# A change to a kernel

A Trainium2 kernel in raw Bass. Each change is traced through the code before it is run; then its result is given, and at the end why.

## The inputs

From the reference program:

~~~python
kernel_name = 'mk_decoder_preln_d1_seqx_r4_0616a1'
~~~

The reference program's inputs, by name, type and shape:

~~~text
x: float32 [32, 128, 512]
ctx_2048: float32 [32, 128, 512]
L0_attn_Wq: float32 [512, 512]
L0_attn_Wk: float32 [512, 512]
L0_attn_Wv: float32 [512, 512]
L0_attn_Wo: float32 [512, 512]
L0_attn_lq1: float32 [16]
L0_attn_lk1: float32 [16]
L0_attn_lq2: float32 [16]
L0_attn_lk2: float32 [16]
L0_xattn_Wq: float32 [128, 128]
L0_xattn_bq: float32 [128]
L0_xattn_Wk: float32 [128, 128]
L0_xattn_bk: float32 [128]
L0_xattn_Wv: float32 [128, 128]
L0_xattn_bv: float32 [128]
L0_xattn_Wo: float32 [128, 128]
L0_xattn_bo: float32 [128]
L0_ffn_gate_w: float32 [512, 32]
L0_ffn_w_gate: float32 [32, 512, 352]
L0_ffn_w_up: float32 [32, 512, 352]
L0_ffn_w_down: float32 [32, 352, 512]
L0_ffn_sw_gate: float32 [512, 704]
L0_ffn_sw_up: float32 [512, 704]
L0_ffn_sw_down: float32 [704, 512]
~~~

## The kernel

This version passes the check below. Parts that the changes do not touch are left out, as marked.

~~~python
import itertools
import math
import numpy as np
import concourse.bass as bass
from concourse import mybir
from contextlib import ExitStack
NB = 32
BLK = 256
NBLK = 127
ROOM = 4096
NROW = 32 * ROOM
LAMBDA_INIT = 0.8 - 0.6 * math.exp(-0.3 * 12)
BIG = 3.0e38
C_ID, C_TRI, C_ONE, C_SEL, C_COS, C_SIN, C_MSK, C_AB, C_BI = 0, 128, 256, 384, 512, 1024, 1536, 1664, 1667
C_BA = C_BI + 1
C_END = C_BA + 32
C_N = C_END + 1
# ... lines 18 to 24 stand in the diff
NTOK = NB * 128
FAR = 1.0e6
f32, f32r, bf16, i32 = mybir.dt.float32, mybir.dt.float32r, mybir.dt.bfloat16, mybir.dt.int32
ALU, ACT, AX = mybir.AluOpType, mybir.ActivationFunctionType, mybir.AxisListType
def drain(g):
    for _ in g:
        pass
def rest(n):
    for _ in range(n):
# ... lines 34 to 40 stand in the diff
        do("tops", m)
        if u == 0:
            do("load_x", b + 3)
            do("evict_v", b)
            do("copy_o", b - 2)
            do("wo", b - 2)
        if u == 1:
            do("q", b + 1)
        if u == 2:
            do("k", b + 1)
        if u == 3:
            do("v", b + 1)
        do("exps", m)
        do("weigh", m - 1)
        do("values", m - 2)
        do("turned", m - 1)
        do("copy_aw", m - 1)
        do("scaled", m - 2)
        if u == 0:
            do("turn_x", b + 1)
            do("copy_x", b + 1)
        if u == 1:
            do("add_x", b - 2)
            do("store_x", b - 2)
            do("square", b - 1)
        if u == 2:
            do("evict_q", b + 1)
            do("mean_square", b - 1)
            do("rms", b - 1)
            do("stats", b + 2)
        if u == 3:
            do("evict_k", b + 1)
# ... lines 73 to 142 stand in the diff
         [("s", n, s, NBLK + 2 + s) for n in range(PRE, NB) for s in range(2)])
N = len(ITEMS)
class Counts:
    def __init__(self):
        self.last = {}
        self.load, self.turn, self.out, self.row = {}, {}, {}, {}
        self.loaded, self.turned_by, self.outs = [], [], []
        y, rows, self.y = 0, 0, {}
        for n, (kind, a, i, k) in enumerate(ITEMS):
            self.last[k] = n
            if i == 0:
                self.loaded.append(n)
            self.load[n] = len(self.loaded) - 1
            if kind == "m" or i == 0:
                self.turned_by.append(n)
            self.turn[n] = len(self.turned_by) - 1
# ... lines 159 to 171 left out
        self.sums = []
        for a in range(PRE, NB):
            self.sums.append(a)
            if a - PRE < PRE:
                self.sums.append(a - PRE)
        self.sum = {a: c for c, a in enumerate(self.sums)}
    def load_free(self, f):
        n = self.loaded[f - NX]
        if ITEMS[n][0] == "s":
            return self.turn[n] + 1, 0
        return self.turn[n + 1] + 1, self.row[n + 1] + 1
# ... lines 183 to 251 left out
p_bo p_xT p_q p_k p_v p_s p_aw p_pv p_oT p_wo p_r p_vx p_tp p_nt p_at p_av p_su p_rc p_wx p_x3 p_g p_rk
p_cnt p_acr p_pl p_x p_gu p_h p_y
a_le a_xT a_qA a_vA a_e a_awT a_sq a_oT a_nt a_nm a_ng a_rc a_hi a_vh a_px a_ox a_x3 a_sg a_xt a_si a_ht a_sp
v_idb v_one v_lam v_bo v_pad v_na v_nx v_n3 v_xn v_qB v_kT v_nm v_nb v_cc v_aw v_o v_ms v_on v_x1 v_t
v_top v_r16 v_on2 v_x2 v_rt v_m v_si v_tab v_pl v_wr v_xt v_h v_ht v_y v_sp v_sum v_end
l_mh l_z l_vh l_pad l_na l_nx l_n3 l_tt l_ms l_lo l_tk""".split()
def build(nc, I, out):
    top = ExitStack()
    with top:
        def sb(stack, name, shape, dt=f32):
            return stack.enter_context(nc.sbuf_tensor(name, shape, dt))
        S = {n: top.enter_context(nc.semaphore("s_" + n)) for n in SIGNALS}
        XS = nc.dram_tensor("xs_sorted", (NROW, 512), f32, kind="Internal").ap()
        XE = nc.dram_tensor("xs_beside", (NROW, RE), f32, kind="Internal").ap()
        ps = top.enter_context(nc.psum_tensor("ps", [128, 8 * 512], f32))
        def bank(i, a=0, b=512):
            return ps[:, i * 512 + a:i * 512 + b]
        X1 = nc.dram_tensor("x_attended", (NB, 128, 512), f32, kind="Internal").ap()
        XN = nc.dram_tensor("x_normed", (NB, 128, 512), f32, kind="Internal").ap()
        AC = [nc.dram_tensor("sum_%d" % q, (NTOK + 128, 512), f32, kind="Internal").ap() for q in range(2)]
        KQ = nc.dram_tensor("kq_parts", (2, 2, 2, 128, 512), f32, kind="Internal").ap()
        CST = sb(top, "CST", [128, C_N])
        ident = CST[:, C_ID:C_ID + 128]
        mh = sb(top, "mh", [128, 16])
        zt = sb(top, "zt", [128, 1024])
        SI = sb(top, "SI", [128, NB, 8], i32)
        SV = sb(top, "SV", [128, 32])
        RM = sb(top, "RM", [128, 2, 32])
# ... lines 280 to 284 left out
        ox = sb(ax, "ox", [128, 512])
        rc = sb(ax, "rc", [128, 16, 32])
        on2 = sb(ax, "on2", [128, 2, 2, 512])
        x3 = sb(ax, "x3", [128, 2, 512])
# ... lines 289 to 291 left out
        XB = sb(ax, "XB", [128, NXB, 512])
# ... lines 293 to 332 left out
        xm = sb(ax, "xm", [128, 512])
        sX = sb(ax, "sX", [128, 2])
        sY = sb(ax, "sY", [128, 2])
# ... lines 336 to 341 left out
        R16 = sb(ax, "R16", [128, 2, 16])
        bo = sb(ax, "bo", [128, 1])
        G = sb(ax, "G", [128, 10])
# ... lines 345 to 347 left out
        LM = sb(ax, "LM", [128, 34])
# ... lines 349 to 385 left out
        block = top.enter_context(nc.Block())
        @block.tensor
        def _(pe):
            def turn(src, bk):
                for c in range(4):
                    m = pe.transpose(bank(bk, 128 * c, 128 * c + 128), src(c), ident)
                return m
# ... lines 393 to 397 left out
            def scores(m):
                b, u = divmod(m, 4)
# ... lines 400 to 419 left out
            def turn_x(b):
                pe.wait_ge(S["v_xn"], b + 1)
                bank0("a_xT", b + 1)
                turn(lambda c: xn[:, 128 * c:128 * c + 128], 0).then_inc(S["p_xT"], 1)
# ... lines 424 to 445 left out
            def turned(m):
                pe.wait_ge(S["v_aw"], m + 1)
                bank0("a_awT", m + 1)
                turn(lambda c: aw[:, c, :], 0).then_inc(S["p_aw"], 1)
            def values(m):
                b, u = divmod(m, 4)
# ... lines 452 to 463 left out
            def turn_o(b):
# ... lines 465 to 467 left out
                turn(lambda c: on[:, 128 * c:128 * c + 128], 0).then_inc(S["p_oT"], 1)
# ... lines 469 to 480 left out
            def top(n):
                b, r = divmod(n, 16)
# ... lines 483 to 491 left out
            def maxima(b, hh):
                g = 2 * b + hh
# ... lines 494 to 498 left out
            def score(n):
                g, r = divmod(n, 8)
# ... lines 501 to 511 left out
            def apply(g, sc):
                b, hh = divmod(g, 2)
# ... lines 514 to 520 left out
                for j in range(4):
                    e = pe.matmul(ps[32 * j:32 * j + 32, 7 * 512:8 * 512], vh[:, b % 2, sc, 4 * hh + j, :],
# ... lines 523 to 525 left out
            def last(b, hh):
                apply(2 * b + hh, 3)
            def rotate(b, kq, pm):
                if kq == 0:
                    pe.wait_ge(S["d_c%d" % (b % 2)], 16 * (b // 2 + 1))
                else:
                    pe.wait_ge(S["a_nm"], b + 1)
                bank0("v_t", 4 * b + 2 * kq + pm + 1)
                pe.matmul(bank(0), WX[:, 2 * kq + pm, :], xm[:, :] if kq else cx[:, b % 2, :], start=True, stop=True
                          ).then_inc(S["p_r"], 1)
            def keys_of(b, i):
                bank0("a_vh", 2 * b + i + 1)
                for j in range(2):
                    e = pe.matmul(bank(0, 256 * j, 256 * j + 256), cx[:, b % 2, 256 * i + 128 * j:256 * i + 128 * j + 128],
                                  WV[:, :], start=True, stop=True)
                e.then_inc(S["p_vx"], 1)
            def sums(b, hh):
# ... lines 543 to 552 stand in the diff
                bank0("v_on2", g + 1)
                turn(lambda c: rc[:, 4 * c:4 * c + 4, :], 0).then_inc(S["p_rc"], 1)
            def join(b):
                pe.wait_ge(S["v_on2"], 2 * b + 2)
                bank0("v_x2", b + 1)
                for hh in range(2):
                    e = pe.matmul(bank(0), WO[:, hh, :], on2[:, b % 2, hh, :], start=(hh == 0), stop=(hh == 1))
                e.then_inc(S["p_wx"], 1)
            def turn_g(b):
                pe.wait_ge(S["a_ng"], b + 1)
                bank0("a_x3", b + 1)
                turn(lambda c: x3[:, b % 2, c:512:4], 0).then_inc(S["p_x3"], 1)
            def gate(b):
                pe.wait_ge(S["a_x3"], b + 1)
                bank0("v_rt", 15 * b + 2)
# ... lines 568 to 570 left out
            def rank(b):
                pe.wait_ge(S["v_m"], b + 1)
                if b == 0:
                    pe.wait_ge(S["v_pad"], 1)
                bank0("v_rt", 15 * b + 13)
                pe.matmul(bank(0, 0, 32), CST[:, C_TRI:C_TRI + 128], M[:, :], start=True, stop=False)
                pe.matmul(bank(0, 0, 32), CST[:, C_ONE:C_ONE + 128], RM[:, b % 2, :],
                          start=False, stop=True).then_inc(S["p_rk"], 1)
            def cross_step(name, b, *at):
                steps = {"top": top, "score": score, "maxima": maxima, "last": last, "rotate": rotate,
                         "keys_of": keys_of, "sums": sums, "shares": shares, "join": join, "turn_g": turn_g, "gate": gate,
                         "rank": rank}
                if name in steps and 0 <= b < (16 * NB if name in ("score", "top") else NB):
                    steps[name](b, *at)
            pe.wait_ge(S["d_cst"], 16)
            pe.wait_ge(S["d_w"], 192)
# ... lines 587 to 593 stand in the diff
            cross_part(cross_step)
            pe.wait_ge(S["v_end"], 1)
            pe.wait_ge(S["a_px"], 16 * NB)
            def three(out_, lh, rh, first, last):
                pe.matmul(out_, lh(0), rh(0), start=first, stop=False)
                pe.matmul(out_, lh(0), rh(1), start=False, stop=False)
                return pe.matmul(out_, lh(1), rh(0), start=False, stop=last)
            def s1(n):
                kind, a, i, k = ITEMS[n]
                if kind == "s" and i == 1:
                    return
                t, f = C.turn[n], C.load[n]
                q = t % 2
                rows = XI[:, f % NX, i, :]
# ... lines 608 to 614 left out
            def s2(n):
                kind, a, i, k = ITEMS[n]
                q, xq = n % 2, C.turn[n] % 2
                pe.wait_ge(S["v_xt"], C.turn[n] + 1)
# ... lines 619 to 651 left out
            def table():
                pe.wait_ge(S["v_xt"], 1)
                pe.matmul(bank(0, 0, 32), CST[:, C_ONE:C_ONE + 128], RM[:, NB % 2, :],
# ... lines 655 to 659 left out
            def places():
                pe.wait_ge(S["v_pl"], 2)
                pe.wait_ge(S["v_xt"], 2)
                pe.matmul(bank(1, 0, 256), CST[:, C_ONE:C_ONE + 128], dg[:, :, :],
# ... lines 664 to 669 left out
        def _(act):
# ... lines 671 to 675 left out
            def evict_q(b):
# ... lines 677 to 679 left out
                act.activation(qA[:, b % 2, :, :], bank(5), ACT.Copy, scale=CST[:, C_AB:C_AB + 1]).then_inc(S["a_qA"], 1)
# ... lines 681 to 685 left out
            def exps(m):
# ... lines 687 to 690 left out
                sums = ps[:, 512 * (1 + 2 * d):512 * (3 + 2 * d)].rearrange("p (h k) -> p h k", k=128)
                for h in range(8):
                    e = act.activation(PA[:, d, h, :], sums[:, h, :], ACT.Exp, bias=nb4[:, d, h:h + 1], scale=0.25,
# ... lines 694 to 715 left out
                    {"copy_x": copy_x, "evict_q": evict_q, "evict_v": evict_v, "square": square, "copy_o": copy_o}[name](n)
            def maxima(b, hh):
                g = 2 * b + hh
                act.wait_ge(S["p_nt"], g + 1)
                if g:
                    act.wait_ge(S["d_nt"], 32 * g)
                else:
                    act.wait_ge(S["d_w"], 192)
                act.activation(NT[:, :], ps[0:4, 0:512], ACT.Copy).then_inc(S["a_nt"], 1)
            def score(n):
                act.wait_ge(S["p_at"], n + 1)
                if n >= 4:
                    act.wait_ge(S["p_av"], (n - 4) // 2 + 1)
                act.activation(PX[:, n % 4, :, :], ps[:, 5 * 512:7 * 512], ACT.Exp, scale=0.25).then_inc(S["a_px"], 1)
            def norm_m(b):
# ... lines 731 to 737 stand in the diff
                act.wait_ge(S["l_n3"], 3 * b + 3)
# ... lines 739 to 745 stand in the diff
                if b >= 2:
                    act.wait_ge(S["d_hl%d" % kq], 16 * (b - 1))
                act.activation(HI[:, b % 2, kq, :], T1[:, kq, 0, :], ACT.Copy).then_inc(S["a_hi"], 1)
            def keys_of(b, i):
                act.wait_ge(S["p_vx"], 2 * b + i + 1)
                if b == 0:
                    act.wait_ge(S["l_vh"], 2)
                if b >= 2:
                    act.wait_ge(S["p_av"], 8 * (b - 1))
                act.activation(vh[:, b % 2, 2 * i:2 * i + 2, :, 0:16].rearrange("p s h d -> p (s h) d"),
                               bank(0).rearrange("p (s h) -> p s h", h=32)[:, :, 0:16],
                               ACT.Copy).then_inc(S["a_vh"], 1)
            def copy_v(b, hh):
                g = 2 * b + hh
                act.wait_ge(S["p_av"], 4 * g + 4)
                if g:
                    act.wait_ge(S["v_on2"], g)
                act.activation(ox[:, :], bank(7), ACT.Copy).then_inc(S["a_ox"], 1)
            def expand(b, hh):
                g = 2 * b + hh
                act.wait_ge(S["v_r16"], g + 1)
                if g:
                    act.wait_ge(S["p_rc"], g)
                act.activation(rc[:, :, :], R16[:, hh, :].unsqueeze(2).broadcast_to([128, 16, 32]), ACT.Copy
                               ).then_inc(S["a_rc"], 1)
            def turn_g(b):
                act.wait_ge(S["p_x3"], b + 1)
# ... lines 773 to 789 stand in the diff
            def split(k):
                q = k % 2
                act.wait_ge(S["d_wt%d" % q], 64 * (k // 2 + 1))
                if k >= 2:
                    act.wait_ge(S["p_gu"], C.last[k - 2] + 1)
                for w in range(2):
                    for c in range(0, 4, 2):
                        act.activation(WG[q][:, 0, w, c:c + 2, :], WL[:, q, w, c:c + 2, :],
                                       ACT.Copy).then_inc(S["a_sp"], 1)
                        yield
                        yield
                if k >= 2:
                    act.wait_ge(S["p_y"], C.last[k - 2] + 1)
                for r, c0, c1 in ((128, 0, 2), (96, 2, 3)):
                    act.activation(WD[q][0:r, 0, c0:c1, :], DL[0:r, q, c0:c1, :], ACT.Copy).then_inc(S["a_sp"], 1)
                    yield
                    yield
            def s1(n):
# ... lines 808 to 810 left out
                t = C.turn[n]
# ... lines 812 to 829 left out
            def s4(n):
                kind, a, i, k = ITEMS[n]
                if n in C.out and kind == "s":
                    o = C.out[n]
                    act.wait_ge(S["v_y"], C.y[n])
                    act.dma_start(AC[1][128 * a:128 * a + 128, :], YO[:, o % NO, :]).then_inc(S["d_e%d" % o], 16)
            second_part(none, split, none, s1, s2, s3, s4, none, none)
        @block.vector
        def _(dve):
            def statistics(src, which, first, b):
                s, m = st6[:, which, :], mv[:, which, :]
                dve.bn_stats(s, src).then_inc(S[first], 1)
                dve.wait_ge(S[first], 2 * b + 1)
                dve.bn_aggr(m, s).then_inc(S[first], 1)
            def normed(src, dst, stats, last, final, b):
                dve.wait_ge(S[last], 3 * b + 3)
                dve.tensor_scalar(dst, src, stats[:, 0:1], stats[:, 1:2], ALU.subtract, ALU.mult).then_inc(S[final], 1)
            def stats(b):
                dve.wait_ge(S["d_x%d" % (b % NXB)], 16 * (b // NXB + 1))
                if b:
                    dve.wait_ge(S["v_xn"], b)
                statistics(XB[:, b % NXB, :], 0, "v_na", b)
            def norm_x(b):
                if b:
                    dve.wait_ge(S["p_xT"], b)
                normed(XB[:, b % NXB, :], xn[:, :], sA, "l_na", "v_xn", b)
            def tops(m):
# ... lines 857 to 860 left out
                sums = ps[:, 512 * (1 + 2 * d):512 * (3 + 2 * d)].rearrange("p (h k) -> p h k", k=128)
                dve.tensor_reduce(nm[:, :], sums, AX.X, ALU.max, negate=True).then_inc(S["v_nm"], 1)
# ... lines 863 to 866 left out
            def evict_q(b):
# ... lines 868 to 870 left out
                dve.tensor_scalar(qB[:, b % 2, :, :], bank(5), CST[:, C_AB + 1:C_AB + 2], None,
# ... lines 872 to 877 left out
            def weigh(m):
# ... lines 879 to 881 left out
                dve.reciprocal(RS[:, u, :], s2).then_inc(S["v_cc"], 1)
                dve.reciprocal(R1[:, u, :], s1).then_inc(S["v_cc"], 1)
# ... lines 884 to 896 left out
            def scaled(m):
                b, u = divmod(m, 4)
# ... lines 899 to 908 left out
            def mean_square(b):
# ... lines 910 to 912 left out
                dve.tensor_reduce(MS[:, :], SQ[:, :, :], AX.X, ALU.add).then_inc(S["v_ms"], 1)
# ... lines 914 to 917 left out
            def add_x(b):
                x = XB[:, b % NXB, :]
                dve.wait_ge(S["p_wo"], b + 1)
                dve.tensor_tensor(x, bank(6), x, ALU.add).then_inc(S["v_x1"], 1)
            def self_step(name, n):
                if name in ("tops", "weigh", "scaled"):
                    if 0 <= n < 4 * NB:
                        {"tops": tops, "weigh": weigh, "scaled": scaled}[name](n)
                elif name in ("stats", "norm_x", "evict_q", "evict_k", "mean_square", "norm_o", "add_x") and 0 <= n < NB:
                    {"stats": stats, "norm_x": norm_x, "evict_q": evict_q, "evict_k": evict_k,
                     "mean_square": mean_square, "norm_o": norm_o, "add_x": add_x}[name](n)
            def top(n):
                b, r = divmod(n, 16)
                g, p, qc = n // 8, r // 4 % 2, r % 4
                dve.wait_ge(S["p_tp"], n + 1)
                if r % 8 == 0 and g >= 2:
                    dve.wait_ge(S["p_nt"], g - 1)
                bk = 1 + 2 * (n % 2)
# ... lines 936 to 943 stand in the diff
            def stats_g(b):
# ... lines 945 to 951 stand in the diff
                if pm == 0 and b:
                    dve.wait_ge(S["l_lo"], 2 * b + kq - 1)
                dve.scalar_tensor_tensor(out=T1[:, kq, pm, :], in0=bank(0), scalar=BX[:, w:w + 1],
# ... lines 955 to 968 stand in the diff
            def gate(b):
                r0 = 15 * b
# ... lines 971 to 990 stand in the diff
                dve.match_replace(LM2[:, :], m8[:, :], LM[:, :], -BIG).then_inc(S["v_rt"], 1)
                dve.wait_ge(S["v_rt"], r0 + 9)
                if b:
                    dve.wait_ge(S["p_rk"], b)
                dve.tensor_scalar(M[:, :], LM2[:, 0:32], -BIG, None, ALU.is_equal).then_inc(S["v_m"], 1)
                dve.wait_ge(S["v_m"], b + 1)
                dve.tensor_tensor(RM[:, 1 - d, :], RM[:, d, :], M[:, :], ALU.add)
            def weights(b):
                d, r0 = b % 2, 15 * b
                dve.wait_ge(S["a_sg"], b + 1)
                dve.tensor_scalar(SG[:, :], SG[:, :], 1.0, None, ALU.add).then_inc(S["v_rt"], 1)
                dve.wait_ge(S["v_rt"], r0 + 10)
                dve.reciprocal(SG[:, :], SG[:, :]).then_inc(S["v_rt"], 1)
                dve.wait_ge(S["v_rt"], r0 + 11)
# ... lines 1005 to 1007 left out
                dve.reciprocal(SM[:, :], SM[:, :]).then_inc(S["v_si"], 1)
                dve.wait_ge(S["v_si"], 3 * b + 2)
                if b >= 2:
                    dve.wait_ge(S["d_sc%d" % d], 192 * (b // 2))
                dve.tensor_scalar(e3[:, d, X_SG:X_SG + 32], SG[:, :], SM[:, 0:1], None, ALU.mult).then_inc(S["v_rt"], 1)
            def rank(b):
                d, r0 = b % 2, 15 * b
                dve.wait_ge(S["p_rk"], b + 1)
                dve.tensor_tensor(SV[:, :], bank(0, 0, 32), CST[:, C_BA:C_BA + 32],
                                  ALU.add).then_inc(S["v_rt"], 1)
                dve.wait_ge(S["v_rt"], r0 + 13)
                dve.tensor_tensor(e3[:, d, X_SV:X_SV + 32], SV[:, :], M[:, :], ALU.mult).then_inc(S["v_rt"], 1)
                dve.tensor_scalar(e3[:, d, X_TOK:X_TOK + 1], CST[:, C_BI:C_BI + 1], float(128 * b), None, ALU.add)
                dve.wait_ge(S["v_rt"], r0 + 14)
                dve.max(S8[:, :], e3[:, d, X_SV:X_SV + 32]).then_inc(S["v_rt"], 1)
                dve.wait_ge(S["v_rt"], r0 + 15)
# ... lines 1024 to 1030 stand in the diff
            dve.tensor_copy(idb[:, :], ident).then_inc(S["v_idb"], 1)
            dve.tensor_copy(mkb[:, :, :], CST[:, C_MSK:C_MSK + 128].unsqueeze(1).broadcast_to([128, 4, 128])
                            ).then_inc(S["v_idb"], 1)
            dve.tensor_copy(NT[:, :].rearrange("p (r k) -> p r k", k=128),
                            CST[0:4, C_ONE:C_ONE + 128].unsqueeze(1).broadcast_to([4, 4, 128])).then_inc(S["v_one"], 1)
            dve.wait_ge(S["d_w"], 192)
            dve.tensor_tensor(lm[:, :, :], LQ[:, 0:4:2, :], LQ[:, 1:4:2, :], ALU.mult).then_inc(S["v_lam"], 1)
            dve.wait_ge(S["v_lam"], 1)
            dve.tensor_reduce(ls[:, :], lm[:, :, :], AX.X, ALU.add).then_inc(S["v_lam"], 1)
            dve.wait_ge(S["a_le"], 1)
            dve.tensor_tensor(neglam[:, :], le[:, 1:2], le[:, 0:1], ALU.subtract).then_inc(S["v_lam"], 1)
            dve.wait_ge(S["v_lam"], 3)
            dve.tensor_scalar(neglam[:, :], neglam[:, :], -LAMBDA_INIT, None, ALU.add).then_inc(S["v_lam"], 1)
            dve.memset(G[:, :], BIG)
            dve.memset(LM[:, :], BIG)
# ... lines 1046 to 1052 stand in the diff
            dve.wait_ge(S["a_px"], 16 * NB)
            dve.wait_ge(S["l_n3"], 3 * NB)
            for q in range(2):
                dve.wait_ge(S["d_sc%d" % q], 192 * NB // 2)
                dve.wait_ge(S["d_xs%d" % q], 16 * NB // 2)
                dve.wait_ge(S["d_xn%d" % q], 16 * NB // 2)
            dve.memset(jk[:, :, :], 0.0).then_inc(S["v_end"], 1)
            def split(k):
                q = k % 2
                m = 0
                for w in range(2):
                    for c in range(0, 4, 2):
                        yield
                        m += 1
                        dve.wait_ge(S["a_sp"], 6 * k + m)
# ... lines 1068 to 1077 left out
            def s1(n):
# ... lines 1079 to 1081 left out
                t, f = C.turn[n], C.load[n]
# ... lines 1083 to 1141 left out
            def table():
# ... lines 1143 to 1158 left out
                dve.tensor_scalar(er[:, 3:4], CST[:, C_BI:C_BI + 1], cu[:, 1, 31:32], FAR, ALU.is_ge,
                                  ALU.mult).then_inc(S["v_tab"], 1)
                dve.tensor_scalar(er[:, 2:3], CST[:, C_BI:C_BI + 1], 1.0, cu[:, 1, 31:32], ALU.add,
# ... lines 1162 to 1164 left out
                for q, (b0, b1) in enumerate(((cu[:, 1, :], CST[:, C_ONE:C_ONE + 32]), (cu[:, 1, :], nbf[:, :]),
# ... lines 1166 to 1190 left out
            def places():
                dve.wait_ge(S["p_pl"], 1)
                for i in range(2):
                    if i:
                        dve.wait_ge(S["v_pl"], 5)
                    dve.tensor_scalar(pl[:, 0, :], bank(1, 0, 128), CST[:, C_BI:C_BI + 1], float(128 * i), ALU.add,
# ... lines 1197 to 1204 left out
        def _(pool):
# ... lines 1206 to 1228 left out
            def stats_m(b):
                if b:
                    pool.wait_ge(S["a_nm"], b)
                power(b, 1, sX, "v_nx", "l_nx")
            def stats_g(b):
                if b:
                    pool.wait_ge(S["a_ng"], b)
                power(b, 2, sY, "v_n3", "l_n3")
            def total(b, kq):
                pool.wait_ge(S["v_t"], 4 * b + 2 * kq + 2)
                pool.tensor_tensor(T1[:, kq, 0, :], T1[:, kq, 0, :], T1[:, kq, 1, :], ALU.add).then_inc(S["l_tt"], 1)
            def low(b, kq):
# ... lines 1241 to 1246 left out
            def spread(b, k):
# ... lines 1248 to 1250 left out
                    pool.wait_ge(S["a_ng"], b + 1)
                    if b == 0:
                        pool.wait_ge(S["d_z"], 16 * NZ)
                        pool.wait_ge(S["l_pad"], 1)
                for rows, beside in ((XS, x3), (XE, e3)):
                    pool.indirect_dma_start(
                        out=rows[:, :], out_offset=bass.IndirectOffsetOnAxis(ap=SI[:, b, k:k + 1], axis=0),
                        in_=beside[:, d, :], in_offset=None).then_inc(S["d_sc%d" % d], 16)
            def cross_step(name, b, *at):
                steps = {"stats_m": stats_m, "stats_g": stats_g, "total": total, "low": low, "spread": spread}
                if name in steps and 0 <= b < (16 * NB if name in ("score", "top") else NB):
                    steps[name](b, *at)
            pool.memset(mh[:, :], -0.5).then_inc(S["l_mh"], 1)
            pool.memset(zt[:, :], 0.0).then_inc(S["l_z"], 1)
            pool.memset(vh[:, :, :, :, :], 0.0).then_inc(S["l_vh"], 1)
# ... lines 1266 to 1272 stand in the diff
            pool.wait_ge(S["v_end"], 1)
            def s1(n):
                kind, a, i, k = ITEMS[n]
                if kind == "s":
                    return
                r, f = C.row[n], C.load[n]
                tok, end = EI[:, f % NX, i, X_TOK:X_TOK + 1], CST[:, C_END:C_END + 1]
                pool.wait_ge(S["v_wr"], r + 1)
                if r:
                    pool.wait_ge(S["l_tk"], 3 * r)
                pool.tensor_scalar(tg[:, 0:1], WR[:, r % 4:r % 4 + 1], 0.0, None, ALU.is_gt).then_inc(S["l_tk"], 1)
                pool.tensor_tensor(tg[:, 1:2], tok, end, ALU.subtract).then_inc(S["l_tk"], 1)
                pool.wait_ge(S["l_tk"], 3 * r + 2)
                pool.tensor_scalar(TI[:, r % 8:r % 8 + 1], tg[:, 0:1], tg[:, 1:2], end, ALU.mult,
                                   ALU.add).then_inc(S["l_tk"], 1)
            def added(n):
# ... lines 1289 to 1298 left out
                pool.indirect_dma_start(
                    out=AC[r % 2][:, :], out_offset=bass.IndirectOffsetOnAxis(ap=TI[:, r % 8:r % 8 + 1], axis=0),
                    in_=YO[:, o % NO, :], in_offset=None, compute_op=ALU.add).then_inc(S["d_o%d" % (o % NO)], 16)
            def load_sum(c):
                if c >= len(C.sums):
# ... lines 1304 to 1306 left out
                a = C.sums[c]
                for q in range(2):
                    pool.dma_start(CB[:, c % NC, q, :], AC[q][128 * a:128 * a + 128, :]
# ... lines 1310 to 1326 left out
        def _(sp):
            def load_x(b):
                if b >= NXB:
                    sp.wait_ge(S["d_st%d" % (b % NXB)], 16 * (b // NXB))
                sp.dma_start(XB[:, b % NXB, :], I["x"][b, :, :]).then_inc(S["d_x%d" % (b % NXB)], 16)
            def store_x(b):
                sp.wait_ge(S["v_x1"], b + 1)
                sp.dma_start(X1[b, :, :], XB[:, b % NXB, :]).then_inc(S["d_st%d" % (b % NXB)], 16)
# ... lines 1335 to 1337 left out
                if name == "store_x" and 0 <= n < NB:
                    store_x(n)
                if name == "load_x" and n == 4:
                    zeros()
            def zeros():
                sp.wait_ge(S["l_z"], 1)
                for z in zrows:
                    sp.dma_start(z, zt[:, :]).then_inc(S["d_z"], 16)
                for e in range(32):
                    sp.dma_start(XE[ROOM * e:ROOM * e + BLK, :].rearrange("(p i) d -> p (i d)", i=2), zt[:, 0:2 * RE]
                                 ).then_inc(S["d_z"], 16)
                for i in range(NB // 2):
                    sp.dma_start(AC[1][256 * i:256 * i + 256, :].rearrange("(p i) d -> p (i d)", i=2), zt[:, 0:1024]
                                 ).then_inc(S["d_z"], 16)
# ... lines 1352 to 1359 stand in the diff
                    sp.wait_ge(S["d_xs%d" % (b % 2)], 16 * ((b - NXB) // 2 + 1))
                sp.dma_start(XB[:, q, :], X1[b, :, :]).then_inc(S["d_x%d" % q], 16)
            def load_c(b):
                if b >= 2:
                    sp.wait_ge(S["p_vx"], 2 * (b - 1))
                    sp.wait_ge(S["p_r"], 4 * (b - 2) + 2)
                sp.dma_start(cx[:, b % 2, :], I["ctx"][b, :, :]).then_inc(S["d_c%d" % (b % 2)], 16)
            def maxima(b, hh):
                sp.wait_ge(S["a_nt"], 2 * b + hh + 1)
                for i in range(2):
                    sp.dma_start(QS[64 * i + 48:64 * i + 49, b % 2, 2 * hh:2 * hh + 2, :].bitcast(f32),
                                 NT[2 * i:2 * i + 2, :].bitcast(f32)).then_inc(S["d_nt"], 16)
            def away(b, kq):
                d = b % 2
                sp.wait_ge(S["l_lo"], 2 * b + kq + 1)
                if b >= 2:
                    sp.wait_ge(S["p_tp"], 16 * (b - 1))
                sp.dma_start(KQ[d, kq, :, :, :].rearrange("r p t -> p r t"), HL[:, d, kq, :, :].bitcast(f32)
                             ).then_inc(S["d_hl%d" % kq], 16)
            def stack(b, kq, hh):
                d = b % 2
                to, done = (KS, QS)[kq], S["d_s%d" % (2 * d + hh)]
                parts = KQ[d, kq, :, :, :].rearrange("r (p i c) t -> i r c p t", i=2, c=16)
                sp.wait_ge(S["d_hl%d" % kq], 16 * (b + 1))
                if b >= 2:
                    sp.wait_ge(S["p_at"], 16 * (b - 2) + 8 * hh + 8)
                for i in range(2):
                    for r, row in ((0, 16 * kq), (1, 16 * kq + 16), (0, 32 * (1 - kq))):
                        sp.dma_start(to[64 * i + row:64 * i + row + 16, d, 2 * hh:2 * hh + 2, :].bitcast(f32),
# ... lines 1389 to 1395 stand in the diff
            def cross_step(name, b, *at):
                steps = {"maxima": maxima, "away": away, "stack": stack, "join": join, "norm_g": norm_g,
                         "load_y": load_y, "load_c": load_c}
                if name in steps and 0 <= b < (16 * NB if name in ("score", "top") else NB):
                    steps[name](b, *at)
            sp.dma_start(CST[:, :], I["cst"]).then_inc(S["d_cst"], 16)
            load_x(0)
            for n, w in enumerate(("Wq", "Wk", "Wv", "Wo")):
                sp.dma_start(WA[:, n, :, :], I[w].rearrange("(c p) n -> p c n", p=128)).then_inc(S["d_w"], 16)
            sp.dma_start(WX[:, :, :], I["wx"]).then_inc(S["d_w"], 16)
            sp.dma_start(WV[:, :], I["wv"]).then_inc(S["d_w"], 16)
            sp.dma_start(WO[:, :, :], I["wo"]).then_inc(S["d_w"], 16)
            sp.dma_start(BX[:, :], I["bx"]).then_inc(S["d_w"], 16)
            sp.dma_start(GW[:, :, :], I["gate_w"].rearrange("(p c) n -> p c n", c=4)).then_inc(S["d_w"], 16)
            sp.dma_start(LQ[:, :, :], I["lq"].partition_broadcast(128)).then_inc(S["d_w"], 16)
            sp.wait_ge(S["v_one"], 1)
# ... lines 1412 to 1418 stand in the diff
            def land(k):
                q, w = k % 2, SETS[k]
                if k >= 2:
                    sp.wait_ge(S["a_sp"], 6 * (k - 1))
                    sp.wait_ge(S["v_sp"], 6 * (k - 1))
                done = S["d_wt%d" % q]
                if isinstance(w, str):
                    s = int(w[1])
                    for i, name in enumerate(("sw_gate", "sw_up")):
                        sp.dma_start(WL[:, q, i, :, :], I[name][:, 352 * s:352 * s + 352]
                                     .rearrange("(p c) n -> p c n", c=4)).then_inc(done, 16)
                    sp.dma_start(DL[:, q, 0:2, :], I["sw_down"][352 * s:352 * s + 256, :]
                                 .rearrange("(c p) n -> p c n", p=128)).then_inc(done, 16)
                    sp.dma_start(DL[0:96, q, 2, :], I["sw_down"][352 * s + 256:352 * s + 352, :]).then_inc(done, 16)
# ... lines 1433 to 1477 left out
def constants():
# ... lines 1479 to 1483 left out
    c[:, C_SEL:C_SEL + 128] = p[:, None] == (p[None, :] // 32) * 32 + 16
# ... lines 1485 to 1500 left out
def laid_out(inputs):
# ... lines 1502 to 1513 left out
    for hh in range(2):
        for j in range(4):
            rows = 16 * (4 * hh + j) + np.arange(16)
            wv[:, 128 * hh + 32 * j:128 * hh + 32 * j + 16] = g["L0_xattn_Wv"][rows, :].T
            wo[32 * j:32 * j + 16, hh, :] = g["L0_xattn_Wo"][:, rows].T
            bx[32 * j:32 * j + 16, 4 + hh] = g["L0_xattn_bv"][rows]
    bx[:, 6] = g["L0_xattn_bo"]
    a = {
        "x": g["x"], "ctx": g["ctx_2048"], "cst": constants(), "wx": wx, "wv": wv, "wo": wo, "bx": bx,
        "Wq": g["L0_attn_Wq"], "Wk": g["L0_attn_Wk"], "Wv": g["L0_attn_Wv"], "Wo": g["L0_attn_Wo"],
        "lq": np.stack([g["L0_attn_lq1"], g["L0_attn_lk1"], g["L0_attn_lq2"], g["L0_attn_lk2"]]),
# ... lines 1525 to 1541 left out
~~~

## The check

Each version is built for the chip and then run in the instruction-level simulator with its race detector on. The run must end, and the outputs must be finite and agree with the reference within bounds. A version can fail by a data race, a semaphore race, a deadlock, NaN or inf, wrong values, a read of memory that it has not written, or a refusal by the build. The simulator fills memory that was never written with NaN and refuses most reads of bytes that still belong to an earlier tile. The race detector takes semaphore waits and drains, with what follows from them, as order. Queue order serves between TensorE's matmuls and transposes, except in the row-tile case below; on another engine it does not order a compute instruction's write after an earlier compute instruction's read, whatever the distance. It also counts as data races, when nothing orders them, two engines on one PSUM bank and 32-partition quadrant, reads included; two matmuls from different row tiles of one tiling mode into one bank and quadrant; and two Pool instructions in which different Q7 cores both read or both write the same 16 partitions, the cores being counted from each operand's start partition. A wait on an engine's compute instruction covers its earlier compute instructions. Most reads of SBUF or PSUM bytes last written under another tensor's name are refused, padding included.

## Change 1, to the kernel above

~~~diff
--- before.py
+++ after.py
@@ -18,7 +18,7 @@
 NZ = 64 + NB // 2 + 2
 NXB = 6
 XL = [len(range(q, NB, NXB)) for q in range(NXB)]
-LAG = 12
+LAG, AHEAD = 12, 28
 PRE = 4
 NX, NO, NC = 3, 4, 4
 RE, X_SV, X_SG, X_TOK = 80, 0, 32, 64
@@ -34,7 +34,10 @@
         yield
 def none(*_):
     return iter(())
-def self_part(do):
+def place_of(b):
+    q = (b + 2) % NXB
+    return q, (b + 2) // NXB - (q < 2)
+def self_part(do, do_cross):
     for m in range(-8, 4 * NB + 6):
         b, u = divmod(m, 4)
         do("scores", m)
@@ -73,70 +76,75 @@
             do("norm_o", b - 1)
             do("turn_o", b - 1)
             do("norm_x", b + 2)
+        if m >= 4 * NB + 6 - AHEAD:
+            cross_round(do_cross, m - (4 * NB + 6))
 def cross_part(do):
-    for n in range(-28, 16 * (NB + 4)):
-        b, r = divmod(n, 16)
-        if 0 <= n - LAG < 16 * NB:
-            do("score", n - LAG)
-        if 0 <= n < 16 * NB:
-            do("top", n)
-        if r == 0:
-            do("rank", b - 4)
-            do("expand", b - 2, 1)
-            do("stats_g", b - 3)
-        if r == 1:
-            do("maxima", b - 1, 1)
-            do("norm_m", b + 1)
-        if r in (2, 3, 5, 6):
-            do("rotate", b + 1, r // 5, (r - 2) % 3)
-        if r == 2:
-            do("norm_g", b - 3)
-        if r == 4:
-            do("shares", b - 2, 1)
-            do("total", b + 1, 0)
-            do("load_y", b + 2)
-        if r == 5:
-            do("last", b - 1, 0)
-            do("high", b + 1, 0)
-        if r == 6:
-            do("copy_v", b - 1, 0)
-            do("low", b + 1, 0)
-        if r == 7:
-            do("sums", b - 1, 0)
-            do("total", b + 1, 1)
-            do("away", b + 1, 0)
-        if r == 8:
-            do("keys_of", b, 0)
-            do("expand", b - 1, 0)
-            do("high", b + 1, 1)
-        if r == 9:
-            do("maxima", b, 0)
-            do("low", b + 1, 1)
-            do("stats_m", b + 2)
-            do("stack", b + 1, 0, 0)
-        if r == 10:
-            do("shares", b - 1, 0)
-            do("away", b + 1, 1)
-        if r == 11:
-            do("turn_g", b - 3)
-        if r == 12:
-            do("keys_of", b, 1)
-            do("stack", b + 1, 1, 0)
-        if r == 13:
-            do("gate", b - 3)
-            do("last", b - 1, 1)
-            do("load_c", b + 2)
-            do("stack", b + 1, 0, 1)
-        if r == 14:
-            do("join", b - 2)
-            do("choose", b - 3)
-            do("copy_v", b - 1, 1)
-            do("stack", b + 1, 1, 1)
-        if r == 15:
-            do("sums", b - 1, 1)
-            do("weights", b - 3)
-        if r >= 10:
-            do("spread", b - 4, r - 10)
+    for n in range(16 * (NB + 4)):
+        cross_round(do, n)
+def cross_round(do, n):
+    b, r = divmod(n, 16)
+    if 0 <= n - LAG < 16 * NB:
+        do("score", n - LAG)
+    if 0 <= n < 16 * NB:
+        do("top", n)
+    if r == 0:
+        do("keys_of", b, 0)
+        do("expand", b - 2, 1)
+        do("stats_g", b - 3)
+    if r == 1:
+        do("maxima", b - 1, 1)
+        do("narrow", b - 4)
+        do("norm_m", b + 1)
+    if r in (2, 3, 5, 6):
+        do("rotate", b + 1, r // 5, (r - 2) % 3)
+    if r == 4:
+        do("shares", b - 2, 1)
+        do("choose", b - 4)
+        do("norm_g", b - 3)
+        do("total", b + 1, 0)
+        do("load_y", b + 2)
+    if r == 5:
+        do("last", b - 1, 0)
+        do("high", b + 1, 0)
+    if r == 6:
+        do("copy_v", b - 1, 0)
+        do("low", b + 1, 0)
+    if r == 7:
+        do("sums", b - 1, 0)
+        do("weights", b - 4)
+        do("total", b + 1, 1)
+        do("away", b + 1, 0)
+    if r == 8:
+        do("rank", b - 4)
+        do("expand", b - 1, 0)
+        do("high", b + 1, 1)
+    if r == 9:
+        do("maxima", b, 0)
+        do("low", b + 1, 1)
+        do("stats_m", b + 2)
+        do("stack", b + 1, 0, 0)
+    if r == 10:
+        do("shares", b - 1, 0)
+        do("away", b + 1, 1)
+    if r == 11:
+        do("turn_g", b - 3)
+    if r == 12:
+        do("keys_of", b, 1)
+        do("stack", b + 1, 1, 0)
+    if r == 13:
+        do("gate", b - 3)
+        do("last", b - 1, 1)
+        do("load_c", b + 2)
+        do("stack", b + 1, 0, 1)
+    if r == 14:
+        do("join", b - 2)
+        do("copy_v", b - 1, 1)
+        do("stack", b + 1, 1, 1)
+    if r == 15:
+        do("sums", b - 1, 1)
+        do("soften", b - 3)
+    if r >= 10:
+        do("spread", b - 4, r - 10)
 SETS = ["s0", "s1"] + list(range(NBLK)) + ["s0", "s1"]
 ITEMS = ([("s", n, s, s) for n in range(PRE) for s in range(2)] +
          [("m", b, i, b + 2) for b in range(NBLK) for i in range(2)] +
@@ -543,10 +551,7 @@
                 g = 2 * b + hh
                 pe.wait_ge(S["a_ox"], g + 1)
                 bank0("v_r16", g + 1)
-                for c in range(4):
-                    e = pe.matmul(bank(0, 4 * c, 4 * c + 4), ox[:, 128 * c:128 * c + 128],
-                                  CST[:, C_SEL:C_SEL + 128:32], start=True, stop=True)
-                e.then_inc(S["p_su"], 1)
+                turn(lambda c: ox[:, 128 * c:128 * c + 128], 0).then_inc(S["p_su"], 1)
             def shares(b, hh):
                 g = 2 * b + hh
                 pe.wait_ge(S["a_rc"], g + 1)
@@ -587,7 +592,7 @@
             for hh in range(2):
                 m = pe.matmul(bank(7, 0, 1), WO[:, hh, :], BX[:, 4 + hh:5 + hh], start=(hh == 0), stop=(hh == 1))
             m.then_inc(S["p_bo"], 1)
-            self_part(self_step)
+            self_part(self_step, cross_step)
             pe.wait_ge(S["a_e"], 4 * NB)
             pe.wait_ge(S["a_vA"], NB)
             pe.wait_ge(S["v_x1"], NB)
@@ -731,7 +736,7 @@
                 act.wait_ge(S["l_nx"], 3 * b + 3)
                 if b:
                     act.wait_ge(S["p_r"], 4 * b)
-                act.activation(xm[:, :], XB[:, b % NXB, :], ACT.Identity, bias=sX[:, 0:1], scale=sX[:, 1:2]
+                act.activation(xm[:, :], XB[:, place_of(b)[0], :], ACT.Identity, bias=sX[:, 0:1], scale=sX[:, 1:2]
                                ).then_inc(S["a_nm"], 1)
             def norm_g(b):
                 d = b % 2
@@ -739,7 +744,7 @@
                 if b >= 2:
                     act.wait_ge(S["d_sc%d" % d], 192 * (b // 2))
                     act.wait_ge(S["d_xn%d" % d], 16 * (b // 2))
-                act.activation(x3[:, d, :], XB[:, b % NXB, :], ACT.Identity, bias=sY[:, 0:1], scale=sY[:, 1:2]
+                act.activation(x3[:, d, :], XB[:, place_of(b)[0], :], ACT.Identity, bias=sY[:, 0:1], scale=sY[:, 1:2]
                                ).then_inc(S["a_ng"], 1)
             def high(b, kq):
                 act.wait_ge(S["l_tt"], 2 * b + kq + 1)
@@ -773,17 +778,17 @@
                 if b:
                     act.wait_ge(S["p_g"], b)
                 act.activation(x3T[:, :, :], bank(0), ACT.Copy).then_inc(S["a_x3"], 1)
-            def choose(b):
+            def soften(b):
                 act.wait_ge(S["v_rt"], 15 * b + 2)
                 act.activation(SG[:, :], SG[:, :], ACT.Exp).then_inc(S["a_sg"], 1)
             def cross_step(name, b, *at):
                 steps = {"score": score, "maxima": maxima, "norm_m": norm_m, "norm_g": norm_g, "high": high,
-                         "keys_of": keys_of, "copy_v": copy_v, "expand": expand, "turn_g": turn_g, "choose": choose}
+                         "keys_of": keys_of, "copy_v": copy_v, "expand": expand, "turn_g": turn_g, "soften": soften}
                 if name in steps and 0 <= b < (16 * NB if name in ("score", "top") else NB):
                     steps[name](b, *at)
             act.wait_ge(S["v_lam"], 2)
             act.activation(le[:, :], ls[:, :], ACT.Exp).then_inc(S["a_le"], 1)
-            self_part(self_step)
+            self_part(self_step, cross_step)
             cross_part(cross_step)
             act.wait_ge(S["v_end"], 1)
             act.wait_ge(S["p_rk"], NB)
@@ -936,8 +941,8 @@
                 dve.tensor_reduce(NM[:, g % 2, qc, p:4:2], ps[:, 512 * bk:512 * bk + 1024].rearrange("p (i k) -> p i k", k=512),
                                   AX.X, ALU.max, negate=True).then_inc(S["v_top"], 1)
             def stats_m(b):
-                q = b % NXB
-                dve.wait_ge(S["d_x%d" % q], 16 * (XL[q] + b // NXB + 1))
+                q, before = place_of(b)
+                dve.wait_ge(S["d_x%d" % q], 16 * (XL[q] + before + 1))
                 if b:
                     dve.wait_ge(S["l_nx"], 3 * b)
                 statistics(XB[:, q, :], 1, "v_nx", b)
@@ -945,7 +950,7 @@
                 dve.wait_ge(S["v_x2"], b + 1)
                 if b:
                     dve.wait_ge(S["l_n3"], 3 * b)
-                statistics(XB[:, b % NXB, :], 2, "v_n3", b)
+                statistics(XB[:, place_of(b)[0], :], 2, "v_n3", b)
             def rotate(b, kq, pm):
                 w, tab = 2 * kq + pm, (C_COS, C_SIN)[pm]
                 dve.wait_ge(S["p_r"], 4 * b + w + 1)
@@ -955,14 +960,14 @@
                                          in1=CST[:, tab:tab + 512], op0=ALU.add, op1=ALU.mult).then_inc(S["v_t"], 1)
             def sums(b, hh):
                 dve.wait_ge(S["p_su"], 2 * b + hh + 1)
-                dve.reciprocal(R16[:, hh, :], bank(0, 0, 16)).then_inc(S["v_r16"], 1)
+                dve.reciprocal(R16[:, hh, :], bank(0)[:, 16:512:32]).then_inc(S["v_r16"], 1)
             def shares(b, hh):
                 dve.wait_ge(S["p_rc"], 2 * b + hh + 1)
                 if b >= 2:
                     dve.wait_ge(S["p_wx"], b - 1)
                 dve.tensor_tensor(on2[:, b % 2, hh, :], bank(0), ox[:, :], ALU.mult).then_inc(S["v_on2"], 1)
             def join(b):
-                y = XB[:, b % NXB, :]
+                y = XB[:, place_of(b)[0], :]
                 dve.wait_ge(S["p_wx"], b + 1)
                 dve.scalar_tensor_tensor(out=y, in0=bank(0), scalar=bo[:, 0:1], in1=y, op0=ALU.add,
                                          op1=ALU.add).then_inc(S["v_x2"], 1)
@@ -971,20 +976,22 @@
                 dve.wait_ge(S["p_g"], b + 1)
                 dve.tensor_copy(LM[:, 0:32], bank(0, 0, 32)).then_inc(S["v_rt"], 1)
                 dve.tensor_scalar(SG[:, :], bank(0, 0, 32), -1.0, None, ALU.mult).then_inc(S["v_rt"], 1)
-                groups = LM[:, 0:32].rearrange("p (g k) -> p g k", k=8)
+            def narrow(b):
+                r0 = 15 * b
                 dve.wait_ge(S["v_rt"], r0 + 1)
-                dve.tensor_reduce(G[:, 0:4], groups, AX.X, ALU.max).then_inc(S["v_rt"], 1)
+                dve.tensor_reduce(G[:, 0:4], LM[:, 0:32].rearrange("p (g k) -> p g k", k=8), AX.X, ALU.max).then_inc(S["v_rt"], 1)
                 dve.wait_ge(S["v_rt"], r0 + 3)
                 dve.max(m8[:, :], G[:, :]).then_inc(S["v_rt"], 1)
                 dve.wait_ge(S["v_rt"], r0 + 4)
                 dve.match_replace(G2[:, :], m8[:, :], G[:, :], -BIG).then_inc(S["v_rt"], 1)
                 dve.wait_ge(S["v_rt"], r0 + 5)
                 dve.tensor_scalar(KP[:, :], G2[:, 0:4], -BIG, -1e30, ALU.not_equal, ALU.mult).then_inc(S["v_rt"], 1)
+            def choose(b):
+                d, r0 = b % 2, 15 * b
+                groups = LM[:, 0:32].rearrange("p (g k) -> p g k", k=8)
                 dve.wait_ge(S["v_rt"], r0 + 6)
                 dve.tensor_tensor(groups, groups, KP[:, :].unsqueeze(2).broadcast_to([128, 4, 8]),
                                   ALU.add).then_inc(S["v_rt"], 1)
-            def choose(b):
-                d, r0 = b % 2, 15 * b
                 dve.wait_ge(S["v_rt"], r0 + 7)
                 dve.max(m8[:, :], LM[:, :]).then_inc(S["v_rt"], 1)
                 dve.wait_ge(S["v_rt"], r0 + 8)
@@ -1024,7 +1031,7 @@
                 dve.tensor_scalar(SI[:, b, :], S8[:, :], -1.0, None, ALU.add).then_inc(S["v_si"], 1)
             def cross_step(name, b, *at):
                 steps = {"top": top, "stats_m": stats_m, "stats_g": stats_g, "rotate": rotate, "sums": sums, "shares": shares,
-                         "join": join, "gate": gate, "choose": choose, "weights": weights, "rank": rank}
+                         "join": join, "gate": gate, "narrow": narrow, "choose": choose, "weights": weights, "rank": rank}
                 if name in steps and 0 <= b < (16 * NB if name in ("score", "top") else NB):
                     steps[name](b, *at)
             dve.wait_ge(S["d_cst"], 16)
@@ -1046,7 +1053,7 @@
             dve.memset(RM[:, :, :], 0.0).then_inc(S["v_pad"], 1)
             dve.wait_ge(S["p_bo"], 1)
             dve.tensor_tensor(bo[:, :], bank(7, 0, 1), BX[:, 6:7], ALU.add).then_inc(S["v_bo"], 1)
-            self_part(self_step)
+            self_part(self_step, cross_step)
             cross_part(cross_step)
             dve.wait_ge(S["v_rt"], 15 * NB)
             dve.wait_ge(S["p_rk"], NB)
@@ -1266,7 +1273,7 @@
             pool.wait_ge(S["l_vh"], 1)
             pool.memset(vh[:, :, :, :, 16:17], 1.0).then_inc(S["l_vh"], 1)
             pool.wait_ge(S["l_mh"], 1)
-            self_part(self_step)
+            self_part(self_step, cross_step)
             pool.wait_ge(S["v_x1"], NB)
             pool.memset(e3[:, :, X_TOK:RE], 0.0).then_inc(S["l_pad"], 1)
             cross_part(cross_step)
@@ -1352,8 +1359,8 @@
                 for q in range(2):
                     sp.dma_start(AC[q][NTOK:NTOK + 128, :], zt[:, 0:512]).then_inc(S["d_z"], 16)
             def load_y(b):
-                q = b % NXB
-                if b < NXB:
+                q, before = place_of(b)
+                if before == 0:
                     sp.wait_ge(S["d_st%d" % q], 16 * XL[q])
                 else:
                     sp.wait_ge(S["a_ng"], b - NXB + 1)
@@ -1389,7 +1396,7 @@
                                      parts[i, r][:, 2 * hh:2 * hh + 2, :]).then_inc(done, 16)
             def join(b):
                 sp.wait_ge(S["v_x2"], b + 1)
-                sp.dma_start(AC[0][128 * b:128 * b + 128, :], XB[:, b % NXB, :]).then_inc(S["d_xs%d" % (b % 2)], 16)
+                sp.dma_start(AC[0][128 * b:128 * b + 128, :], XB[:, place_of(b)[0], :]).then_inc(S["d_xs%d" % (b % 2)], 16)
             def norm_g(b):
                 sp.wait_ge(S["a_ng"], b + 1)
                 sp.dma_start(XN[b, :, :], x3[:, b % 2, :]).then_inc(S["d_xn%d" % (b % 2)], 16)
@@ -1412,7 +1419,7 @@
             for i in range(2):
                 sp.dma_start(KS[64 * i + 48:64 * i + 49, :, :, :].rearrange("p d q t -> p (d q) t").bitcast(f32),
                              NT[i:i + 1, :].unsqueeze(1).broadcast_to([1, 8, 512]).bitcast(f32)).then_inc(S["d_w"], 16)
-            self_part(self_step)
+            self_part(self_step, cross_step)
             cross_part(cross_step)
             sp.wait_ge(S["v_end"], 1)
             sp.wait_ge(S["p_rk"], NB)
~~~

### Trace

1. Hunks in diff order.
- `LAG, AHEAD = 12, 28`: new constant.
- `place_of(b)`: new XB slot map and prior-use count. `self_part` takes `do_cross`.
- The end of each `self_part` round with `m >= 4 * NB + 6 - AHEAD` runs `cross_round(do_cross, m - (4 * NB + 6))`. `cross_part` starts at n = 0. Inside a round `keys_of(b,0)` and `rank` swap r (8 and 0), `choose`, `weights` and `norm_g` move, and `narrow` and `soften` are new.
- PE `sums`: four transposes of ox into bank 0 instead of four selector matmuls; `p_su`.
- ACT `norm_m`, `norm_g`: XB slot by `place_of`. ACT `choose` becomes `soften`; SG, `a_sg`.
- DVE `stats_m`, `stats_g`, `join`: XB slot, and the `d_x` count. `sums` reads bank 0 columns 16::32. `gate` is split into `gate`, `narrow`, `choose`; `v_rt`.
- SP `load_y`, `join`: XB slot and the `d_st` wait.
- Five engines call `self_part(self_step, cross_step)`.

2. Round mapping. `self_part` runs m from -8 to 133, with 4*NB+6 = 134. The new branch starts at m = 106, giving n = -28, and ends at m = 133, giving n = -1. `cross_part` continues at n = 0. The old rounds -28..-1 are all kept, once each, in the same order.

3. `place_of`. b = 0: q = 2, before = 0. b = 3: q = 5, before 0. b = 4: q = 0, 6//6 - 1 = 0. b = 5: q = 1, 0. b = 6: q = 2, 8//6 = 1. b = 10: q = 0, 2 - 1 = 1. b = 31: q = 33%6 = 3, before = 5. So `before == 0` exactly for b < 6, and block b-6 has the same slot. `XL`: q = 0 and 1 have 6 self loads, q = 2..5 have 5; the sum is 32. Cross block 0 takes slot 2, last held by self block 26; block 1 takes slot 3 (27), block 4 slot 0 (30), block 5 slot 1 (31). The arithmetic of the `d_x` wait is consistent: for b = 0 it is 16*(5+0+1) = 96.

4. Is the wait in `load_y` reachable where it now stands? `do("load_y", b + 2)` runs at r = 4. divmod(-28, 16) = (-2, 4), so n = -28 calls load_y(0), in the SP queue at the end of round m = 106. It issues `sp.wait_ge(S["d_st%d" % q], 16 * XL[q])`, with q = 2 and XL[2] = len(2, 8, 14, 20, 26) = 5: d_st2 >= 80.

The increments of d_st2 come from `sp.dma_start(X1[b, :, :], XB[:, b % NXB, :]).then_inc(S["d_st%d" % (b % NXB)], 16)` in `store_x`, one per self block with b % 6 == 2. The fifth is store_x(26). `self_part` calls `do("store_x", b - 2)` at u == 1, so block 26 comes at b = 28, m = 4*28 + 1 = 113.

Rounds 107..113 come after 106 in the program of the same SP queue. At m = 106 the SP has issued store_x up to 24 (m = 105, b = 26, u = 1). On slot 2 these are 2, 8, 14 and 20, so d_st2 can reach 64. The wait asks for 80.

5. Could something let SP pass? The helper `cross_step` on SP has "load_y" in its table and the guard `0 <= b < NB` admits b = 0. The call is `self_part(self_step, cross_step)`, so the branch is live on SP. `load_y` for b = 0 takes the `before == 0` arm, so no other arm avoids the wait. No printed line other than `store_x` increments a `d_st` semaphore. `sp.wait_ge` stands in the SP instruction stream and later instructions of that stream are reached only after it; the Trainium skill's DMA page states that semaphore waits happen on the issuing sequencer before dispatch. The store that would supply the last 16 lies behind the wait. Before the change the same load_y(0) ran in `cross_part`, after all 32 stores had been issued, so this did not arise.

6. Consequence for the other engines. load_x(30) belongs to m = 108 and load_x(31) to m = 112, both `do("load_x", b + 3)` at u = 0; SP never issues them. DVE `stats(30)` then waits for `d_x0` 16*6 = 96 and holds at 80. Independently `stats_m(0)` at n = -23, m = 111, waits for d_x2 >= 96, which needs load_y(0). All engines end up blocked.

7. Does anything changed run before m = 106? The main cross rounds do not; the one-time setup code is unaltered. Rounds -8..105 have the old content. No earlier fault is introduced there.

8. Remaining places, briefly. `sums`: transposing 128 columns of ox at chunk c puts ox column 128c + k on partition k... the output is [token columns on partitions swapped], so bank 0 column 128c + t holds ox[t, 128c + p]. ox is p-by-token before the turn (apply writes 32j partitions), so column 128c + 32j + 16 on partition t is the sum row of head j: 16::32 over 512 gives 16 values, in the order 4c + j, as the selector gave. Every column read is written.

9. `v_rt` count: gate gives +1, +2; narrow +3..+6; choose +7..+9; weights +10..+12 region; rank +13..+15. gate(b) at n = 16(b+3)+13, narrow and choose at 16(b+4)+1 and +4, weights at +7, rank at +8, and gate(b+1) at +13. Fifteen per block in order. `soften(b)` waits `15b+2`, and weights waits `a_sg` b+1. `rank` on PE waits `v_m` b+1, from choose at r = 4, ahead of r = 8. spread(b) at r >= 10 follows rank. No cycle shows. `norm_g` on ACT at r = 4 waits `l_n3`, fed by stats_g at r = 0; turn_g at 11 follows.

10. Weighing. The wait of load_y(0) for 80 on d_st2 precedes its own fifth increment in one queue; this holds on every schedule. It is met before any new cross work touches memory. Steps 8 and 9 leave no fault of comparable rank. The forecast is a hang in the SP queue at round m = 106, with the other engines stopping behind it.

Verdict before the run: it deadlocks (chance of passing: 3 in 100).

### Result

The version deadlocked.

~~~text
DeadlockException: Deadlock detected!
simulate(): machine quiescent with 19 timeline(s) still parked — deadlock:
  core 0 I-29254: parked on SemWait { wait: SyncWait { sync_type: semaphore, id: 217, ant_name: Some("s_v_nb"), wait_mode: sem_ge_imm, wait_value: Some(113), wait_reg: None }, receive_overhead_ns: 4 }
  core 0 I-39422: parked on SemWait { wait: SyncWait { sync_type: semaphore, id: 105, ant_name: Some("s_d_x2"), wait_mode: sem_ge_imm, wait_value: Some(96), wait_reg: None }, receive_overhead_ns: 7 }
  core 0 I-4428: parked on SemWait { wait: SyncWait { sync_type: semaphore, id: 219, ant_name: Some("s_v_aw"), wait_mode: sem_ge_imm, wait_value: Some(112), wait_reg: None }, receive_overhead_ns: 12 }
  core 0 I-49480: parked on SemWait { wait: SyncWait { sync_type: semaphore, id: 211, ant_name: Some("s_v_nx"), wait_mode: sem_ge_imm, wait_value: Some(2), wait_reg: None }, receive_overhead_ns: 35 }
[cut]
~~~

## Trying a fix

Step 4's fault: `s_d_x2` at 96 is `stats_m(0)`'s wait for `load_y(0)`, whose `d_st2` wait for 80 precedes store 26. The cut message omits SP. DVE's `add_x(26)`, round 113, also follows `stats_m(0)`, round 111, so both engines' cross rounds must start later.

~~~diff
--- before.py
+++ after.py
@@ -19,5 +19,5 @@
 NXB = 6
 XL = [len(range(q, NB, NXB)) for q in range(NXB)]
-LAG, AHEAD = 12, 28
+LAG, AHEAD = 12, 20
 PRE = 4
 NX, NO, NC = 3, 4, 4
@@ -78,7 +78,7 @@
             do("norm_x", b + 2)
         if m >= 4 * NB + 6 - AHEAD:
-            cross_round(do_cross, m - (4 * NB + 6))
+            cross_round(do_cross, m - (4 * NB + 6) + AHEAD - 28)
 def cross_part(do):
-    for n in range(16 * (NB + 4)):
+    for n in range(AHEAD - 28, 16 * (NB + 4)):
         cross_round(do, n)
 def cross_round(do, n):
~~~

Cross round -28 now follows self round 114, after `add_x(26)` and `store_x(26)` in round 113. `load_y(1)` falls in round 130, after store 27 in round 117. Twenty rounds overlap and `cross_part` continues from -8, so none is lost. The remaining risk is a race the hang hid, in the overlapped rotations on bank 0, in the left-out `power`, or in the moved gate steps; the printed waits look sufficient. Chance of passing: 77 in 100.

The patched version passed the check.

The pass confirms that starting at m = 114 ends the hang and that the overlapped rounds raised no race; the patched version was not run on a chip. The patch cures the fault and gives up 8 of the 28 overlapped rounds. "both engines' cross rounds must start later" is too strong: the calls `load_y(0)` and `stats_m(0)` could be placed later alone, which was not run. The forecast called `power` left out, and the body of `bank0`, which guards the rotations on bank 0, is not printed either, so both of those risks were guesses.

## Why change 1 failed

The deciding rule comes from the code and from the Trainium skill's DMA page: a semaphore wait sits on the issuing sequencer, so an increment that the same stream supplies further on cannot end it. Before the change every cross round followed the whole of `self_part` on each engine, so every `store_x` and `add_x` already stood ahead of the first `load_y` and `stats_m`. A chip would hang too (not run).

The trace in hindsight. The forecast was right. Step 4 decided it, and it holds. Step 6 is false in its order: "DVE `stats(30)` then waits for `d_x0` 16*6 = 96". `stats(30)` belongs to m = 114, while DVE already parks in `stats_m(0)` at m = 111. The second half of that step names this wait correctly, but not that `add_x(26)` stands behind it on DVE, so freeing SP alone would not have been enough. Steps 8 and 9 named no second fault; the patched version keeps the `sums` and `v_rt` code they cleared.

To carry over. When later work is interleaved into an earlier loop, compute for each wait it brings onto an engine the round in which that engine itself issues the last needed increment; if that round comes later in the same stream, the wait cannot end. Do the same for increments that come from another engine: if that increment in turn needs something that stands behind the wait, as `load_y(0)` needs `add_x(26)` behind `stats_m(0)`, the wait cannot end either.
